# Scratch outputs of the masked row-max reductions in the attention phase: one scratch buffer per score bank, two of them placed in the FFN's finished fp8 input buffer

A Trainium2 kernel in raw Bass, reviewed for correctness before it was run.

## The reference

~~~python
import numpy as np
import jax
import jax.numpy as jnp
def _softmax(x, axis=-1):
    return jax.nn.softmax(x, axis=axis)
def _gelu(x):
    return jax.nn.gelu(x, approximate=True)
def _silu(x):
    return jax.nn.silu(x)
def _sigmoid(x):
    return jax.nn.sigmoid(x)
def _layernorm(x, axis=-1, eps=1e-05):
    m = jnp.mean(x, axis=axis, keepdims=True)
    v = jnp.var(x, axis=axis, keepdims=True)
    return (x - m) / jnp.sqrt(v + eps)
def _scatter_add(tgt, idx, src, axis=0):
    return tgt.at[idx].add(src)
def _segment_sum(src, seg, n):
    return jax.ops.segment_sum(src, seg, n)
kernel_name = 'mk_prb_d1_jaxref_r8_66ae17'
def setup_inputs(seed: int=0):
    np.random.seed(seed)
    _w = jnp.asarray
    def _L0_attn_setup():
        import jax, jax.numpy as jnp
        import numpy as np
        HIDDEN = 256
        HEADS = 16
        HEAD_DIM = HIDDEN // HEADS
        NEG = -10000000000.0
        key = jax.random.key(seed)
        k1, k2, k3 = jax.random.split(key, 3)
        x = jax.random.normal(k1, (2, 256, HIDDEN), dtype=jnp.float32)
        w_qkv = jax.random.normal(k2, (HIDDEN, 3 * HIDDEN), dtype=jnp.float32) / np.sqrt(HIDDEN)
        w_out = jax.random.normal(k3, (HIDDEN, HIDDEN), dtype=jnp.float32) / np.sqrt(HIDDEN)
        return {'x': x, 'w_qkv': w_qkv, 'w_out': w_out}
    _L0_attn_in = _L0_attn_setup()
    def _L0_ffn_setup():
        import jax, jax.numpy as jnp
        import numpy as np
        BF16 = jnp.bfloat16
        E4M3 = jnp.float8_e4m3fn
        FEATURES = 256
        HIDDEN = 1024
        B, S = (4, 256)
        def _qdot(x, w, out_dtype=BF16):
            return jnp.dot(x.astype(E4M3), w.astype(E4M3), preferred_element_type=out_dtype)
        key = jax.random.key(seed)
        k1, k2, k3 = jax.random.split(key, 3)
        x = jax.random.normal(k1, (B, S, FEATURES), dtype=BF16)
        w_gating = jax.random.normal(k2, (2, FEATURES, HIDDEN), dtype=jnp.float32) / np.sqrt(FEATURES)
        w_linear = jax.random.normal(k3, (HIDDEN, FEATURES), dtype=jnp.float32) / np.sqrt(HIDDEN)
        return {'x': x, 'w_gating': w_gating, 'w_linear': w_linear}
    _L0_ffn_in = _L0_ffn_setup()
    _d = {'L0_attn_x': _L0_attn_in['x'], 'L0_attn_w_qkv': _L0_attn_in['w_qkv'], 'L0_attn_w_out': _L0_attn_in['w_out'], 'L0_ffn_w_gating': _L0_ffn_in['w_gating'], 'L0_ffn_w_linear': _L0_ffn_in['w_linear']}
    _x0 = _d['L0_attn_x']
    _d['L0_attn_x'] = jax.random.normal(jax.random.fold_in(jax.random.key(seed), 1), (16, 256, 256), dtype=_x0.dtype)
    del _x0
    return _d
def reference(L0_attn_x, L0_attn_w_qkv, L0_attn_w_out, L0_ffn_w_gating, L0_ffn_w_linear):
    def _L0_attn_ref(x, w_qkv, w_out):
        import jax, jax.numpy as jnp
        import numpy as np
        HIDDEN = 256
        HEADS = 16
        HEAD_DIM = HIDDEN // HEADS
        NEG = -10000000000.0
        b, s, _ = x.shape
        qkv = x @ w_qkv
        qkv = qkv.reshape(b, s, 3, HEADS, HEAD_DIM)
        q, k, v = (qkv[:, :, 0], qkv[:, :, 1], qkv[:, :, 2])
        scale = jnp.sqrt(jnp.float32(HEAD_DIM)).astype(x.dtype)
        q = q / scale
        scores = jnp.einsum('bqhd,bkhd->bhqk', q, k)
        causal_mask = jnp.arange(s)[:, None] >= jnp.arange(s)[None, :]
        scores = jnp.where(causal_mask[None, None], scores, NEG)
        attn = jax.nn.softmax(scores, axis=-1)
        out = jnp.einsum('bhqk,bkhd->bqhd', attn, v).reshape(b, s, HIDDEN)
        return out @ w_out
    def _L0_ffn_ref(x, w_gating, w_linear):
        import jax, jax.numpy as jnp
        import numpy as np
        BF16 = jnp.bfloat16
        E4M3 = jnp.float8_e4m3fn
        FEATURES = 256
        HIDDEN = 1024
        B, S = (4, 256)
        def _qdot(x, w, out_dtype=BF16):
            return jnp.dot(x.astype(E4M3), w.astype(E4M3), preferred_element_type=out_dtype)
        ff_gate = _qdot(x, w_gating[0])
        gate_value = jax.nn.gelu(ff_gate)
        ff1 = _qdot(x, w_gating[1])
        activations = gate_value * ff1
        outputs = _qdot(activations, w_linear)
        return outputs
    x = L0_attn_x
    xn = _layernorm(x, axis=-1)
    x = x + _L0_attn_ref(xn, L0_attn_w_qkv, L0_attn_w_out) + _L0_ffn_ref(xn, L0_ffn_w_gating, L0_ffn_w_linear)
    return x
_drawn_inputs = setup_inputs
def setup_inputs(seed=0):
    import zlib
    import numpy as np
    out = dict(_drawn_inputs(seed))
    spreads = {}
    factors = {}
    for name, (base, spread) in spreads.items():
        noise = np.random.default_rng([zlib.crc32(name.encode()), seed]).standard_normal(out[name].shape)
        drawn = base * np.exp(spread * noise) if base else spread * noise
        out[name] = jnp.asarray(drawn.astype(out[name].dtype))
    for name, factor in factors.items():
        out[name] = (out[name] * factor).astype(out[name].dtype)
    return out
~~~

## The kernel before

This version failed with a data race:

~~~text
RaceCondition: Single-core race (core 0)
WRITE(masked) without proper synchronization with prior op WRITE(masked) which is DVE instruction #184, but this WRITE is only synchronized with DVE instructions through #183.
Prior Instruction I-1443 : DVE TENSOR_TENSOR_REDUCE_ADD_MAX wait:S[max_ready]>=2 out=[dt.bfloat16@masked_set:[[512, 128], [1, 256]], dt.float32@row_max_set+1:[[64, 128], [2, 1]]] in=[dt.float32@ps_set+2560:[[4096, 128], [1, 256]], dt.bfloat16@causal_set:[[256, 128], [1, 256]], -300000000000000000000000000000000000000, 1] isa_opcode=174 verify=True op_name=TENSOR_TENSOR_REDUCE_ADD_MAX rd1_en=True subdim=0 shape=CustomDveShape.TTSS imm2=0.0 row=1 perf_max=0 stateful=False 
Current Instruction I-1446 : DVE TENSOR_TENSOR_REDUCE_ADD_MAX wait:S[max_ready]>=3 out=[dt.bfloat16@masked_set:[[512, 128], [1, 256]], dt.float32@row_max_set+5:[[64, 128], [2, 1]]] in=[dt.float32@ps_set+1536:[[4096, 128], [1, 256]], dt.bfloat16@causal_set:[[256, 128], [1, 256]], -300000000000000000000000000000000000000, 1] isa_opcode=174 verify=True op_name=TENSOR_TENSOR_REDUCE_ADD_MAX rd1_en=True subdim=0 shape=CustomDveShape.TTSS imm2=0.0 row=1 perf_max=0 stateful=False 
~~~

Parts that the change does not touch are left out, as marked.

~~~python
from contextlib import ExitStack
import concourse.bass as bass
from concourse import mybir
F32 = mybir.dt.float32
F32R = mybir.dt.float32r
BF16 = mybir.dt.bfloat16
FP8 = mybir.dt.float8e4
ALU = mybir.AluOpType
ACT = mybir.ActivationFunctionType
AXIS_X = mybir.AxisListType.X
P = 128
EPS = 1e-5
MASKED = -1e30
def attention_ffn(nc, x, w_qkv, w_out, w_gating, w_linear, out):
    B, S, D = x.shape
    H = 16
    DH = D // H
    HID = w_linear.shape[0]
    KD = D // P
    TILES = B * S // P
    CT = 4
    C = CT * P
    CHUNKS = TILES // CT
    J = HID // P
    QT = S // P
    HG = 4
    PAIRS = H // 2
    UNITS = 6
    GROUPS = 4
    LAST = B - 1
    NB = 4
    ROW = P // 2 - 1
    WARM_UP = 30
    Q_SCALE = DH ** -0.5
    QLO, QHI, KHI, KLO = range(4)
    x_tiles = x.rearrange("b (t p) d -> p (b t) d", p=P)
    out_tiles = out.rearrange("b (t p) d -> b p t d", p=P)
    xt_store = nc.dram_tensor("xt_store", (B, P, 2 * KD, S), F32, kind="Internal").ap()
    ctx = ExitStack()
    with ctx:
        def sb(name, shape, dt):
            return ctx.enter_context(nc.sbuf_tensor(name, shape, dt))
        def sem(name):
            return ctx.enter_context(nc.semaphore(name))
        xres = sb("xres", [P, TILES, D], F32)
        stack = [sb(f"stack{i}", [P, PAIRS, QT, 2, P], F32R) for i in range(NB)]
        arena = sb("arena", [P, UNITS, 2, 512], F32)
        wg_raw = arena[:, :, :, :].rearrange("p n e b -> p (n e b)")[:, 0:2 * KD * HID].rearrange("p (g k n) -> p g k n", g=2, k=KD)
        wl_raw = arena[:, :, :, :].rearrange("p n e b -> p (n e b)")[:, 2 * KD * HID:2 * KD * HID + J * D].rearrange("p (j n) -> p j n", j=J)
        w_raw = sb("w_raw", [P, KD, 4 * D], F32)
        wq_part = sb("wq_part", [P, 2, KD, 4 * D], F32R)
        wg8 = sb("wg8", [P, 2, KD, HID], FP8)
        wl8 = sb("wl8", [P, J, D], FP8)
        xn = sb("xn", [P, CT, D], F32)
        xt_part = sb("xt_part", [P, 2, KD, C], F32R)
        x8 = sb("x8", [P, 2, KD, C], FP8)
        gate = sb("gate", [P, 2, C], BF16)
        act8 = sb("act8", [P, 2, J, C], FP8)
        ffn = sb("ffn", [P, 2, 2, D], BF16)
        stats = sb("stats", [P, CT, 6], F32)
        mean_var = sb("mean_var", [P, CT, 2], F32)
        var_eps = sb("var_eps", [P, CT], F32)
        rstd = sb("rstd", [P, CT], F32)
        minus_half = sb("minus_half", [P, CT], F32)
        ident = sb("ident", [P, P], F32)
        pick = sb("pick", [P, 2, P], BF16)
        above = sb("above", [P, P // 2], BF16)
        xs = [sb(f"xs{i}", [P, 2, KD, S], F32R) for i in range(2)]
        qk_part = sb("qk_part", [P, 2, QT, 4, P], F32R)
        spare = qk_part[0:2 * DH, 0, 0, :, :].bitcast(F32).rearrange("p (t a) s -> p t a s", a=2)
        v_aug = [sb(f"v_aug{i}", [P, QT, H, 2 * DH], F32) for i in range(3)]
        row_max = sb("row_max", [P, 2, 32], F32)
        max_rows = sb("max_rows", [P, 2, 32], F32)
        y = [w_raw[:, 0, i * QT * D:(i + 1) * QT * D].rearrange("p (t d) -> p t d", t=QT) for i in range(2)]
        causal = sb("causal", [P, QT, P], BF16)
        masked = sb("masked", [P, 2, 2 * P], BF16)
        r_den = sb("r_den", [P, H], F32)
        o_by_q = xn[:, 0:2, :].rearrange("p t s -> p (t s)")
        ot_raw = xn[:, 2:4, :]
        o_norm = w_raw[:, 1, 0:S]
        ot_part = [xt_part[:, :, :, i * S:(i + 1) * S] for i in range(2)]
        ps = ctx.enter_context(nc.psum_tensor("ps", [P, 8, 512], F32))
        gate_ps, up_ps, xt_ps = [ps[:, i, :] for i in (0, 1)], [ps[:, i, :] for i in (2, 3)], [ps[:, i, :] for i in (4, 5)]
        max_ps, misc = ps[:, 3:6, :], ps[:, 6:8, :]
        down_ps = [misc[:, 0, :], misc[:, 1, :]]
        x0_in = [sem(f"x0_in{i}") for i in range(2)]
        x_in = [sem(f"x_in{i}") for i in range(CHUNKS - 1)]
        wg_in = [sem(f"wg_in{i}") for i in range(2)]
        wl_in, wq_in = sem("wl_in"), sem("wq_in")
        wg_cast = [sem(f"wg_cast{i}") for i in range(2)]
        wl_cast, wq_scaled, wq_hi_done, wq_split = sem("wl_cast"), sem("wq_scaled"), sem("wq_hi_done"), sem("wq_split")
        const_step, consts = sem("const_step"), sem("consts")
        stats_step, stats_done, eps_added, rstd_done, xn_done = sem("stats_step"), sem("stats_done"), sem("eps_added"), sem("rstd_done"), sem("xn_done")
        xn_by_pool = sem("xn_by_pool")
        xt_ready, xt_hi, x8_done, xt_lo, xt_stored = sem("xt_ready"), sem("xt_hi"), sem("x8_done"), sem("xt_lo"), sem("xt_stored")
        gate_ready, up_ready, gelu_done, act_done = sem("gate_ready"), sem("up_ready"), sem("gelu_done"), sem("act_done")
        down_ready, ffn_done, residual_done = sem("down_ready"), sem("ffn_done"), sem("residual_done")
        xs_in = [sem(f"xs_in{i}") for i in range(2)]
        qk_ready = [sem(f"qk_ready{i}") for i in range(2)]
        qk_hi = [sem(f"qk_hi{i}") for i in range(2)]
        qk_lo = [sem(f"qk_lo{i}") for i in range(2)]
        v_ones, spare_made, stack_spare = sem("v_ones"), sem("spare_made"), sem("stack_spare")
        v_ready, v_done = sem("v_ready"), sem("v_done")
        stacked = [sem(f"stacked{i}") for i in range(2)]
        max_ready, max_done, max_cleared = sem("max_ready"), sem("max_done"), sem("max_cleared")
        max_turned = [sem(f"max_turned{i}") for i in range(2)]
        max_in = [sem(f"max_in{i}") for i in range(2)]
        exp_ready, exp_done = sem("exp_ready"), sem("exp_done")
        p_masked = [sem(f"p_masked{i}") for i in range(2)]
        pv_ready, o_by_q_done = sem("pv_ready"), sem("o_by_q_done")
        den_done, o_norm_done = sem("den_done"), sem("o_norm_done")
        ot_ready, ot_hi, ot_lo, ot_used = sem("ot_ready"), sem("ot_hi"), sem("ot_lo"), sem("ot_used")
        y_copied, y_done, y_summed = sem("y_copied"), sem("y_done"), sem("y_summed")
        y_stored = [sem(f"y_stored{i}") for i in range(2)]
        block = ctx.enter_context(nc.Block())
        def turn_places(c):
            return (5, 5) if c == 0 else (4, 6) if c == 1 else (3, 5)
        def qk_bank(b, u):
            return ps[:, 4 + (u + b) % 2, :] if b < 2 else misc[:, u, :]
        def v_bank(b):
            return ps[:, 4, :] if b == 0 else misc[:, 0 if b == 2 else 1, :]
        def by_head(w, which):
            return w.rearrange("p (g j u d) -> p g u d j", g=2, u=2, d=DH) if which < 2 else w
        def by_row(w, which):
            return w.rearrange("p (g u d j) -> p g u d j", g=2, u=2, d=DH) if which < 2 else w
        def settled(eng):
            eng.nop(nofuse=True)
        def has(b):
            return 0 <= b < B
        def turned(b, c):
            return 2 * b + c + 1
        def pv_bank(b, c):
            if 2 * b + c == 2 * LAST + 1:
                return ps[:, 5, :]
            return misc[:, 1 if 2 * b + c >= 2 * LAST - 1 else 0, :]
        def out_bank(b):
            return ps[:, 3, :] if b == LAST else ps[:, 4, :] if b == LAST - 1 else misc[:, 0, :]
        def exp_banks(b, ii):
            return ps[:, 3:6, :] if b == LAST and ii == 0 else ps[:, 0:3, :]
        @block.sync
        def _(sp):
            def load_x(c, n, done):
                sp.dma_start(xres[:, c * CT:(c + n) * CT, :], x_tiles[:, c * CT:(c + n) * CT, :]).then_inc(done, 16)
            for i in range(2):
                half = slice(i * CT // 2, (i + 1) * CT // 2)
                sp.dma_start(xres[:, half, :], x_tiles[:, half, :]).then_inc(x0_in[i], 16)
            def load_wg(i):
                half = slice(i * HID // 2, (i + 1) * HID // 2)
                sp.dma_start(wg_raw[:, :, :, half].rearrange("p g k n -> p (g k) n"),
                             w_gating.rearrange("g (k p) n -> p (g k) n", p=P)[:, :, half]).then_inc(wg_in[i], 16)
            load_wg(0)
            load_x(1, 1, x_in[0])
            load_wg(1)
            sp.dma_start(wl_raw, w_linear.rearrange("(j p) n -> p j n", p=P)).then_inc(wl_in, 16)
            load_x(2, 1, x_in[1])
            load_x(3, 1, x_in[2])
            def store_xt(c):
                sp.wait_ge(xt_lo, KD * (c + 1))
                for i in range(C // S):
                    sp.dma_start(xt_store[bass.ds(c * (C // S) + i, 1)].rearrange("b p k s -> (b p) k s"),
                                 xt_part[:, :, :, i * S:(i + 1) * S].rearrange("p a k s -> p (a k) s").bitcast(F32)
                                 ).then_inc(xt_stored, 16)
            store_xt(0)
            sp.dma_start(w_raw[:, :, 0:3 * D], w_qkv.rearrange("(k p) n -> p k n", p=P)).then_inc(wq_in, 16)
            sp.dma_start(w_raw[:, :, 3 * D:4 * D], w_out.rearrange("(k p) n -> p k n", p=P)).then_inc(wq_in, 16)
            load_x(4, 1, x_in[3])
            def load_ahead(c):
                if c + 4 < CHUNKS:
                    load_x(c + 4, 1, x_in[c + 3])
                if c == 2:
                    sp.wait_ge(spare_made, 1)
                if c >= 2:
                    sp.dma_start(stack[c - 2][3:P:4, :, :, :, :].rearrange("p j t a s -> p j (t a s)").bitcast(F32),
                                 qk_part[0:2 * DH, 0, 0, :, :].bitcast(F32).rearrange("p a s -> p (a s)").unsqueeze(1).broadcast_to([2 * DH, PAIRS, 2 * S])
                                 ).then_inc(stack_spare, 16)
            for c in range(1, CHUNKS - 2):
                store_xt(c)
                load_ahead(c)
            def load_xs(b):
                if b >= 2:
                    sp.wait_ge(v_ready, b - 1)
                if b == 2:
                    sp.wait_ge(xt_stored, 16 * B)
                sp.dma_start(xs[b % 2][:, :, :, :].rearrange("p a k s -> p (a k) s").bitcast(F32),
                             xt_store[b]).then_inc(xs_in[b % 2], 16)
            def fill_stack(b, g):
                sp.wait_ge(qk_lo[g], b + 1)
                if b >= NB:
                    sp.wait_ge(exp_ready, 2 * (GROUPS * (b - NB) + 2 * (g + 1)))
                half = slice(4 * g, 4 * g + 4)
                for slot, parts in enumerate((slice(QHI, KLO), slice(QHI, KLO + 1, 2), slice(QLO, KLO, 2))):
                    sp.dma_start(stack[b % NB][slot:P:4, half, :, :, :].bitcast(F32),
                                 qk_part[:, g, :, parts, :].bitcast(F32)).then_inc(stacked[g], 16)
            def place_max(b, c):
                sp.wait_ge(max_turned[c], b + 1)
                for i in range(P // 32):
                    sp.dma_start(stack[b % NB][ROW:P:64, 4 * c:4 * c + 4, :, 0, 32 * i:32 * (i + 1)].bitcast(F32),
                                 max_rows[32 * i:32 * i + 2 * PAIRS, c, :]).then_inc(max_in[c], 16)
            def store_y(b):
                sp.wait_ge(*((y_summed, b - LAST + 3) if b >= LAST - 2 else (y_done, b + 1)))
                sp.dma_start(out_tiles[b], y[b % 2][:, :, :]).then_inc(y_stored[b % 2], 16)
            sp.wait_ge(xt_stored, 16 * (B - 4))
            load_xs(0)
            load_xs(1)
            store_xt(CHUNKS - 2)
            store_xt(CHUNKS - 1)
            sp.wait_ge(stack_spare, 16 * NB)
            for g in range(2):
                fill_stack(0, g)
            load_xs(2)
            for g in range(2):
                fill_stack(1, g)
            for s in range(B + 3):
                if has(s - 1) and s < B:
                    place_max(s - 1, 1)
                if s >= 1 and has(s + 1):
                    fill_stack(s + 1, 0)
                    fill_stack(s + 1, 1)
                if has(s):
                    place_max(s, 0)
                if s == LAST:
                    place_max(s, 1)
                if has(s + 3):
                    load_xs(s + 3)
                if has(s - 3):
                    store_y(s - 3)
            for i in range(2):
                sp.wait_ge(y_stored[i], 16 * (B // 2))
        @block.gpsimd
        def _(pool):
            chain = [0]
# ... lines 232 to 312 left out
            for i in range(2):
                add_ffn(CHUNKS - 1, i)
            def mask(b, c, ii):
                h = GROUPS * b + 2 * c + ii
                pool.wait_ge(exp_done, 2 * h + 1)
                width = 2 * P if ii else P
                diag = arena[:, 3 * c + 2 * ii, :, :].rearrange("p e (h q) -> p (e h) q", q=width)[:, :, 0:P]
                nc.gpsimd.affine_select(diag, diag, pattern=[[0, 1024 // width], [1, P]], compare_op=ALU.is_ge, fill=0.0,
                                        base=0, channel_multiplier=-1).then_inc(p_masked[c], 1)
                pool.wait_ge(exp_done, 2 * h + 2)
                diag = arena[:, 3 * c + 1, ii, :].rearrange("p (h q) -> p h q", q=2 * P)[:, :, 0:P]
                nc.gpsimd.affine_select(diag, diag, pattern=[[0, 2], [1, P]], compare_op=ALU.is_ge, fill=0.0,
                                        base=0, channel_multiplier=-1).then_inc(p_masked[c], 1)
            def split_ot(b, c):
                pool.wait_ge(ot_hi, 2 * b + c + 1)
                nc.gpsimd.tensor_tensor(ot_part[b % 2][:, 1, c, :], ot_raw[:, c, :], ot_part[b % 2][:, 0, c, :].bitcast(F32),
                                        ALU.subtract).then_inc(ot_lo, 1)
            def add_x(b):
                pool.wait_ge(y_copied, b + 1)
                nc.gpsimd.tensor_tensor(y[b % 2][:, :, :], y[b % 2][:, :, :], xres[:, b * QT:(b + 1) * QT, :], ALU.add).then_inc(y_done, 1)
            mask(0, 0, 0)
            mask(0, 0, 1)
            mask(0, 1, 0)
            for s in range(2, B):
                mask(s - 2, 1, 1)
                mask(s - 1, 0, 0)
                mask(s - 1, 0, 1)
                if s == LAST:
                    split_ot(s - 2, 0)
                    mask(s - 1, 1, 0)
                    split_ot(s - 2, 1)
                    continue
                if has(s - 3):
                    add_x(s - 3)
                mask(s - 1, 1, 0)
                split_ot(s - 2, 0)
                split_ot(s - 2, 1)
            mask(LAST - 1, 1, 1)
            mask(LAST, 0, 0)
            add_x(LAST - 3)
            mask(LAST, 0, 1)
            mask(LAST, 1, 0)
            mask(LAST, 1, 1)
            split_ot(LAST, 0)
        @block.vector
        def _(dve):
            def tile(c, i):
                return xres[:, bass.ds(c * CT + i, 1), :].rearrange("p a d -> p (a d)")
            def find_stats(c, i):
                if c == 0 and i % 2 == 0:
                    dve.wait_ge(x0_in[i // 2], 16)
                elif i == 0:
                    dve.wait_ge(x_in[c - 1], 16)
                ins = nc.vector.bn_stats(stats[:, i, :], tile(c, i))
                if i == CT - 1:
                    ins.then_inc(stats_step, 1)
            def aggregate(c):
                dve.wait_ge(stats_step, c + 1)
                settled(dve)
                for i in range(CT):
                    last = nc.vector.bn_aggr(mean_var[:, i, :], stats[:, i, :])
                last.then_inc(stats_done, 1)
            def normalize(c, i):
                if i == 0:
                    dve.wait_ge(rstd_done, c + 1)
                    if c != 0:
                        dve.wait_ge(xt_ready, KD * c)
                ins = nc.vector.tensor_scalar(xn[:, i, :], tile(c, i), mean_var[:, i, 0:1], rstd[:, i:i + 1],
                                              ALU.subtract, ALU.mult)
                if i == (1 if 1 <= c <= 2 else CT - 1):
                    ins.then_inc(xn_done, 1)
            def split_xt(c, k):
                dve.wait_ge(xt_hi, KD * c + k + 1)
                nc.vector.tensor_tensor(xt_part[:, 1, k, :], xt_ps[k][:], xt_part[:, 0, k, :].bitcast(F32),
                                        ALU.subtract).then_inc(xt_lo, 1)
            nc.vector.memset(row_max[:, :, :], 0.0).then_inc(max_cleared, 1)
            for i in range(2):
                nc.vector.memset(v_aug[i][:, :, :, :], 1.0).then_inc(v_ones, 1)
            for i in range(CT):
                find_stats(0, i)
            aggregate(0)
            for i in range(CT):
                normalize(0, i)
            dve.wait_ge(wg_in[0], 16)
            for i in range(2):
                part = slice(i * HID // 4, (i + 1) * HID // 4)
                nc.vector.tensor_copy(wg8[:, :, :, part], wg_raw[:, :, :, part], saturate=False).then_inc(wg_cast[0], 1)
            for i in range(CT):
                find_stats(1, i)
            def split_qk(b, g):
                dve.wait_ge(qk_hi[g], b + 1)
                nc.vector.tensor_tensor(qk_part[:, g, :, QLO:KLO + 1:3, :], qk_bank(b, g).rearrange("p (a t s) -> p t a s", a=2, t=QT),
                                        qk_part[:, g, :, QHI:KLO, :].bitcast(F32), ALU.subtract).then_inc(qk_lo[g], 1)
            def multiply(c, j):
                dve.wait_ge(gelu_done, J * c + j + 1)
                dve.wait_ge(up_ready, J * c + j + 1)
                settled(dve)
                nc.vector.tensor_tensor(act8[:, c % 2, j, :], up_ps[j % 2][:], gate[:, j % 2, :], ALU.mult, saturate=False).then_inc(act_done, 1)
            for j in range(J):
                multiply(0, j)
                if j == 0:
                    aggregate(1)
                if j == 1:
                    dve.wait_ge(wg_in[1], 16)
                    half = slice(HID // 2, HID)
                    nc.vector.tensor_copy(wg8[:, 1, :, half], wg_raw[:, 1, :, half], saturate=False).then_inc(wg_cast[1], 1)
                if j in (2, 3):
                    split_xt(0, j - 2)
                    normalize(1, j - 2)
                if j >= J - 2:
                    for i in range(2):
                        find_stats(2, 2 * (j - J + 2) + i)
            aggregate(2)
            for j in range(J):
                multiply(1, j)
                if j in (0, 1):
                    split_xt(1, j)
                if j == 2:
                    for i in range(2):
                        normalize(2, i)
                if 3 <= j <= 4:
                    for i in range(2):
                        find_stats(3, 2 * (j - 3) + i)
                if j == 5:
                    aggregate(3)
                if j == 6:
                    split_xt(2, 0)
                if j == 7:
                    normalize(3, 0)
            split_xt(2, 1)
            for c in range(2, CHUNKS):
                for j in range(J):
                    multiply(c, j)
                    if c + 1 < CHUNKS and j <= 1:
                        for i in (((1, 2), (3,)) if c == 2 else ((2,), (3,)))[j]:
                            normalize(c + 1, i)
                    if c + 2 < CHUNKS and j in (2, 3):
                        for i in range(2):
                            find_stats(c + 2, 2 * (j - 2) + i)
                    if c + 2 < CHUNKS and j == 4:
                        aggregate(c + 2)
                    if c + 1 < CHUNKS and j in (4, 6):
                        split_xt(c + 1, j // 2 - 2)
                    if c + 2 < CHUNKS and j >= 6:
                        normalize(c + 2, j - 6)
                    if c == CHUNKS - 1 and j in (1, 3):
                        split_qk(0, j // 2)
            for g in range(2):
                split_qk(1, g)
            def find_max(b, c, ii):
                g = GROUPS * b + 2 * c + ii
                dve.wait_ge(max_ready, 2 * g + 1)
                to = row_max[:, c, 0:2 * PAIRS].rearrange("p (u h t) -> p t u h", t=QT, u=2)
                def masked_max(bank, i, u, h):
                    return nc.vector.tensor_tensor_reduce(
                        masked[:, i, :], max_ps[:, bank, i * 2 * P:(i + 1) * 2 * P],
                        causal[:, :, :].rearrange("p a k -> p (a k)"), 1.0, -3e38,
                        ALU.add, ALU.max, to[:, 1, u, h:h + 1])
                if ii == 0:
                    last = nc.vector.tensor_reduce(to[:, 0, :, :], max_ps[:, 0:2, :].rearrange("p e (h k) -> p e h k", k=P),
                                                   axis=AXIS_X, op=ALU.max)
                else:
                    for u in range(2):
                        for i in range(2):
                            last = masked_max(u, i, u, 2 + i)
                last.then_inc(max_done, 1)
                dve.wait_ge(max_ready, 2 * g + 2)
                for i in range(2):
                    last = masked_max(2, i, ii, i)
                last.then_inc(max_done, 1)
            def turn_max(b, c):
                dve.wait_ge(max_done, 2 * (GROUPS * b + 2 * (c + 1)))
                if b == 0:
                    dve.wait_ge(max_cleared, 1)
                if b >= 1:
                    dve.wait_ge(max_in[c], 64 * b)
                nc.vector.transpose(max_rows[:, c, :], row_max[:, c, :]).then_inc(max_turned[c], 1)
            def o_to_rows(b, c):
                dve.wait_ge(pv_ready, 2 * b + c + 1)
                nc.vector.transpose(o_by_q, pv_bank(b, c)).then_inc(o_by_q_done, 1)
            def normalize_o(b, c):
                done = 2 * b + c + 1
                o = o_by_q.rearrange("p (k e) -> p k e", e=2 * DH)
                dve.wait_ge(o_by_q_done, done)
                nc.vector.reciprocal(r_den[:, :], o[:, :, DH]).then_inc(den_done, 1)
                dve.wait_ge(den_done, done)
                nc.vector.tensor_tensor(o_norm[:, :].rearrange("p (k u d) -> p u k d", u=2, d=DH),
                                        o.rearrange("p (u k) e -> p u k e", u=2)[:, :, :, 0:DH],
                                        r_den[:, :].rearrange("p (u k) -> p u k", u=2).unsqueeze(3).broadcast_to([P, 2, S // 32, DH]),
                                        ALU.mult).then_inc(o_norm_done, 1)
                dve.wait_ge(o_norm_done, done)
                if b >= 1:
                    dve.wait_ge(ot_lo, done - 2)
                nc.vector.transpose(ot_raw[:, c, :], o_norm[:, :]).then_inc(ot_ready, 1)
            def round_o(b, c):
                dve.wait_ge(ot_ready, 2 * b + c + 1)
                dve.wait_ge(ot_lo, 2 * b + c)
                dve.wait_ge(ot_used, 2 * b + c - 3)
                nc.vector.tensor_copy(ot_part[b % 2][:, 0, c, :], ot_raw[:, c, :]).then_inc(ot_hi, 1)
            def split_o(b, c):
                dve.wait_ge(ot_hi, 2 * b + c + 1)
                dve.wait_ge(ot_lo, 2 * b + c)
                nc.vector.tensor_tensor(ot_part[b % 2][:, 1, c, :], ot_raw[:, c, :], ot_part[b % 2][:, 0, c, :].bitcast(F32),
                                        ALU.subtract).then_inc(ot_lo, 1)
            def sum_y(b):
                dve.wait_ge(ot_used, 2 * b + 2)
                dve.wait_ge(y_stored[b % 2], 16 * (b // 2))
                nc.vector.tensor_tensor(y[b % 2][:, :, :], out_bank(b).rearrange("p (t d) -> p t d", t=QT),
                                        xres[:, b * QT:(b + 1) * QT, :], ALU.add).then_inc(y_summed, 1)
            find_max(0, 0, 0)
            find_max(0, 0, 1)
            turn_max(0, 0)
            find_max(0, 1, 0)
            split_qk(2, 0)
            find_max(0, 1, 1)
            turn_max(0, 1)
            find_max(1, 0, 0)
            split_qk(2, 1)
            find_max(1, 0, 1)
            turn_max(1, 0)
            find_max(1, 1, 0)
            find_max(1, 1, 1)
            turn_max(1, 1)
            for s in range(2, B):
                o_to_rows(s - 2, 0)
                find_max(s, 0, 0)
                normalize_o(s - 2, 0)
                if has(s + 1):
                    split_qk(s + 1, 0)
                    split_qk(s + 1, 1)
                find_max(s, 0, 1)
                turn_max(s, 0)
                o_to_rows(s - 2, 1)
                find_max(s, 1, 0)
                normalize_o(s - 2, 1)
                find_max(s, 1, 1)
                turn_max(s, 1)
            for c in range(2):
                o_to_rows(LAST - 1, c)
                normalize_o(LAST - 1, c)
                round_o(LAST - 1, c)
                split_o(LAST - 1, c)
            o_to_rows(LAST, 0)
            normalize_o(LAST, 0)
            sum_y(LAST - 2)
            o_to_rows(LAST, 1)
            normalize_o(LAST, 1)
            split_o(LAST, 1)
            sum_y(LAST - 1)
            sum_y(LAST)
        @block.scalar
        def _(act):
            def cast_x(c, k):
                act.wait_ge(xt_ready, KD * c + k + 1)
                settled(act)
                nc.scalar.copy(x8[:, c % 2, k, :], xt_ps[k][:], saturate=False).then_inc(x8_done, 1)
            def round_xt(c, k):
                if c >= 1 and k == 0:
                    act.wait_ge(xt_stored, 16 * (C // S) * c)
                nc.scalar.copy(xt_part[:, 0, k, :], xt_ps[k][:]).then_inc(xt_hi, 1)
            def gelu(c, j):
                act.wait_ge(gate_ready, J * c + j + 1)
                if J * c + j >= 2:
                    act.wait_ge(act_done, J * c + j - 1)
                nc.scalar.activation(gate[:, j % 2, :], gate_ps[j % 2][:], ACT.Gelu_apprx_tanh).then_inc(gelu_done, 1)
            def copy_ffn(c, i):
                act.wait_ge(down_ready, 2 * c + i + 1)
                if c >= 1:
                    act.wait_ge(residual_done, 2 * c + i - 1)
                nc.scalar.copy(ffn[:, i], down_ps[i].rearrange("p (t d) -> p t d", t=2)).then_inc(ffn_done, 1)
            def round_wq(i):
                if i == 0:
                    act.wait_ge(wq_scaled, 1)
                cols = slice(i * D, (i + 1) * D)
                for k in range(KD):
                    last = nc.scalar.copy(by_row(wq_part[:, 0, k, cols], i), by_head(w_raw[:, k, cols], i))
                last.then_inc(wq_hi_done, 1)
            def copy_qk(b, g):
                act.wait_ge(qk_ready[g], b + 1)
                if b == 0:
                    act.wait_ge(stack_spare, 16 * NB)
                if b >= 1:
                    act.wait_ge(stacked[g], 48 * b)
                made = qk_bank(b, g).rearrange("p (a t s) -> p t a s", a=2, t=QT)
                nc.scalar.copy(qk_part[:, g, :, QHI:KLO, :], made).then_inc(qk_hi[g], 1)
            def evacuate_v(b):
                act.wait_ge(v_ready, b + 1)
                if b < 3:
                    act.wait_ge(v_ones, 3)
                else:
                    act.wait_ge(pv_ready, 2 * (b - 2))
                nc.scalar.copy(v_aug[b % 3][:, :, :, 0:DH], v_bank(b).rearrange("p (t h d) -> p t h d", t=QT, h=H)).then_inc(v_done, 1)
            def exponent(b, c, ii):
                h = GROUPS * b + 2 * c + ii
                act.wait_ge(exp_ready, 2 * h + 1)
                if b >= 1 and ii == 0:
                    act.wait_ge(pv_ready, 2 * (b - 1) + c + 1)
                nc.scalar.activation(arena[:, 3 * c + 2 * ii, :, :], exp_banks(b, ii)[:, 0:2, :], ACT.Exp).then_inc(exp_done, 1)
                act.wait_ge(exp_ready, 2 * h + 2)
                nc.scalar.activation(arena[:, 3 * c + 1, ii, :], exp_banks(b, ii)[:, 2, :], ACT.Exp).then_inc(exp_done, 1)
            def round_ot(b, c):
                act.wait_ge(ot_ready, 2 * b + c + 1)
                if b == 0:
                    act.wait_ge(xt_stored, 16 * B)
                else:
                    if b >= 2:
                        act.wait_ge(ot_used, 2 * b + c - 3)
                nc.scalar.copy(ot_part[b % 2][:, 0, c, :], ot_raw[:, c, :]).then_inc(ot_hi, 1)
            def copy_y(b):
                act.wait_ge(ot_used, 2 * b + 2)
                if b >= 2:
# ... lines 624 to 704 left out
        def _(pe):
# ... lines 706 to 723 left out
            def gate_up(c, j):
# ... lines 725 to 733 left out
                for k in range(KD):
                    last = nc.tensor.matmul(gate_ps[j % 2][:], wg8[:, 0, k, j * P:(j + 1) * P], x8[:, c % 2, k, :],
                                            start=(k == 0), stop=(k == KD - 1))
                last.then_inc(gate_ready, 1)
# ... lines 738 to 740 left out
                for k in range(KD):
                    last = nc.tensor.matmul(up_ps[j % 2][:], wg8[:, 1, k, j * P:(j + 1) * P], x8[:, c % 2, k, :],
                                            start=(k == 0), stop=(k == KD - 1))
                last.then_inc(up_ready, 1)
# ... lines 745 to 758 left out
            TERMS = [(a, z, kt) for a, z in ((0, 0), (0, 1), (1, 0)) for kt in range(KD)]
# ... lines 760 to 796 left out
            for piece in range(J // 2):
                down(CHUNKS - 1, piece)
            def put_mask(bank, rows, i):
                first = 64 * i
                nc.tensor.matmul(max_ps[:, bank, :].rearrange("p (h k) -> p h k", k=P)[:, :, first:first + 64],
                                 pick[rows, i, :], above[rows, :].unsqueeze(1).broadcast_to([64, 4, 64]),
                                 start=(i == 0), stop=False, skip_group_check=True)
            def scores(maxima, exps):
                if maxima:
# ... lines 806 to 817 left out
                    for i in range(heads):
                        for u in range(2):
                            rows = slice(64 * u, 64 * u + ROW)
                            last = nc.tensor.matmul(max_ps[:, u, i * width:(i + 1) * width],
                                                    st[rows, 4 * c + 4 - heads + i, ii, 0, :],
                                                    st[rows, 4 * c + 4 - heads + i, 0:width // P, 1, :],
# ... lines 824 to 850 left out
                for i in range(2):
                    cols = slice(i * S, (i + 1) * S)
                    if maxima:
                        rows = slice(64 * ii, 64 * ii + ROW)
                        last_max = nc.tensor.matmul(max_ps[:, 2, cols], st[rows, 4 * c + i, 1, 0, :], st[rows, 4 * c + i, :, 1, :],
                                                    start=True, stop=True)
                    if exps:
# ... lines 858 to 962 left out
_INS = ["L0_attn_x", "L0_attn_w_qkv", "L0_attn_w_out", "L0_ffn_w_gating", "L0_ffn_w_linear"]
_OUTS = [((16, 256, 256), "float32")]
def kernel(**inputs):
# ... lines 966 to 971 left out
    for name in _INS:
        a = _np.ascontiguousarray(inputs[name])
        arrays[f"in_{name}_dram"] = a
        args.append(nc.dram_tensor(f"in_{name}_dram", a.shape, _mybir.dt.from_np(a.dtype), kind="ExternalInput").ap())
    for i, (shape, dtype) in enumerate(_OUTS):
        dt = _mybir.dt.from_np(_np.dtype(dtype))
        args.append(nc.dram_tensor(f"out_{i}_dram", shape, dt, kind="ExternalOutput").ap())
# ... lines 979 to 983 left out
~~~

## The change

The row maximum of the masked scores comes from `tensor_tensor_reduce`, which must also write its elementwise result somewhere, although only the accumulated maximum is used. The change gives each of the three `max_ps` banks its own scratch output, so a reduction never writes bytes that a reduction from another bank has just written. SBUF is nearly full, so the scratch for banks 0 and 1 is a bf16 view of the two halves of `x8`, which is idle once the FFN's gate and up matmuls are done. Bank 2 keeps the dedicated `masked` tensor.

~~~diff
--- before.py
+++ after.py
@@ -72,9 +72,9 @@
         row_max = sb("row_max", [P, 2, 32], F32)
         max_rows = sb("max_rows", [P, 2, 32], F32)
         y = [w_raw[:, 0, i * QT * D:(i + 1) * QT * D].rearrange("p (t d) -> p t d", t=QT) for i in range(2)]
         causal = sb("causal", [P, QT, P], BF16)
-        masked = sb("masked", [P, 2, 2 * P], BF16)
+        masked = [x8[:, i, :, :].rearrange("p k s -> p (k s)").bitcast(BF16).rearrange("p (h k) -> p h k", h=2) for i in range(2)] + [sb("masked", [P, 2, 2 * P], BF16)]
         r_den = sb("r_den", [P, H], F32)
         o_by_q = xn[:, 0:2, :].rearrange("p t s -> p (t s)")
         ot_raw = xn[:, 2:4, :]
         o_norm = w_raw[:, 1, 0:S]
@@ -464,9 +464,9 @@
                 dve.wait_ge(max_ready, 2 * g + 1)
                 to = row_max[:, c, 0:2 * PAIRS].rearrange("p (u h t) -> p t u h", t=QT, u=2)
                 def masked_max(bank, i, u, h):
                     return nc.vector.tensor_tensor_reduce(
-                        masked[:, i, :], max_ps[:, bank, i * 2 * P:(i + 1) * 2 * P],
+                        masked[bank][:, i, :], max_ps[:, bank, i * 2 * P:(i + 1) * 2 * P],
                         causal[:, :, :].rearrange("p a k -> p (a k)"), 1.0, -3e38,
                         ALU.add, ALU.max, to[:, 1, u, h:h + 1])
                 if ii == 0:
                     last = nc.vector.tensor_reduce(to[:, 0, :, :], max_ps[:, 0:2, :].rearrange("p e (h k) -> p e h k", k=P),
~~~

## The check

The check is the build for the chip, then a run in the instruction-level simulator with its race detector on. The run must end, and the outputs must be finite and agree with the reference within bounds. The ways it can end:

A. it passes
B. a data race: two accesses to the same memory (SBUF, PSUM or DRAM) that nothing orders, a PSUM bank conflict among them
C. a semaphore race: a wait that different increments can meet, or an increment or clear that is not ordered with a wait and can change what the wait sees
D. deadlock or hang: instructions wait on each other for ever, whether the build finds the cycle, the simulator stops, or the run times out
E. NaN or inf turns up in an output or on the way
F. wrong values: finite, but they differ from the reference by more than the check allows
G. a read of memory that was never written or still holds another tile's data, or an access out of bounds
H. the build refuses the kernel: no space, an operand or instruction that the hardware rules do not allow, or a check of the builder such as low-precision accumulation
I. the chip stops the program with an error

## The review, before the run

**The race being addressed.** The prior write is `masked_max(2, 0, …)` of `find_max(0,0,0)`, and the current one is `masked_max(0, 0, …)` of `find_max(0,0,1)`. Both wrote `masked[:, 0, :]`. The second waits for `max_ready>=3`, whose matmuls had waited only for the first `max_done` (#183). The detector wants an order even between two Vector writes. The Trainium skill's VectorE page says that the DRAIN does not make a same-engine read-after-write safe.

**Writes inside one `find_max`.** With `ii == 1` the targets are `masked[0][:,0]`, `[0][:,1]`, `[1][:,0]`, `[1][:,1]`, `[2][:,0]`, `[2][:,1]`. All are disjoint. With `ii == 0` only `masked[2]` is written.

**Bank 2 scratch, g to g+1.**
- At g the last write carries `max_done` = 2g+2.
- At g+1 the write waits for `max_ready >= 2g+4`.
- The PE may refill bank 2 only after `max_done >= 2g+2`, or the PSUM bank itself would race.
- That wait is in omitted lines. The old report fits it, since sync through #183 is exactly `max_done >= 1` for banks 0 and 1.

**Banks 0 and 1 scratch, g to g+2.** The next write waits for `max_ready >= 2g+5`. The PE's refill of those banks at g+2 implies `max_done >= 2g+3`, which comes later in Vector order than both writes at g. Ordered.

**`x8` handover.** This place deserves the least trust.
- Readers: the gate and up matmuls read `x8[:, c % 2, k, :]`, so chunk 6 uses half 0 and chunk 7 uses half 1. The last up matmul of c=7, j=7 brings `up_ready` to 64.
- `multiply(7,7)` waits `dve.wait_ge(up_ready, J * c + j + 1)`, which is 64, before any `find_max`. In-order PE completion covers the gate reads and chunk 6.
- Writers: ScalarE's `cast_x` precedes those matmuls through `x8_done`, so that write-after-write is ordered transitively.
- Nothing shown in the attention phase reads `x8`. The reused buffers there are `xn`, `xt_part`, `w_raw` and `arena`.

**Shape and alignment.** Each half is KD·C = 2·512 fp8 bytes, or 512 bf16, or `[2, 256]`. This matches the `[P, 256]` inputs. The halves start 1024 bytes apart, so bf16 alignment holds. `x8` is declared before `masked`. The other visible `bitcast` calls keep the element size; this one goes from one byte to two over a contiguous merged dimension. A refusal there is the main build risk.

**Space.** The listed tensors total about 212,336 bytes per partition, against about 212,992 usable (the Trainium skill's SBUF page). The change adds no allocation, while a separate 2 KiB scratch would not have fitted.

**`row_max`.**
- The columns are distinct: `to[:,0]` for the reduce, `to[:,1,ii,i]` for bank 2, `to[:,1,u,2+i]` for banks 0 and 1.
- `turn_max(0,0)` reads it, and `find_max(1,0,0)` overwrites it after `max_ready >= 9`. That implies `max_done >= 7`, which is incremented after the transpose. For c=1, `max_ready >= 13` implies 11, also after its transpose.
- `turn_max` waits for 2·(4b+2(c+1)), which is exactly the increments made by then.

**`max_rows`.** Four DMAs of 16 make 64 per batch, matching `64 * b`.

**Causal operand.** The earlier run executed the first reductions with `causal` and reported neither a race nor an unwritten read.

**Hang.** No wait or increment changes, and each `find_max` still adds two to `max_done`.

**Values.** The scratch is never read. The accumulated maximum and its seed are unchanged. The masked part of the diagonal blocks is zeroed after the exponential by `affine_select`, so the maximum mainly sets the shift.

**Tail.** `ot_hi` and `ot_lo` have several incrementing engines, but `round_o`, `split_o` and `split_ot` wait on exact running counts. `sum_y(13)` waits `y_stored[1] >= 96`, the six earlier odd stores.

What remains open is the omitted PE waits, the size-changing view, and code past the old stopping point.

Chances: A 75%, B 9%, C 2%, D 2%, E 1%, F 4%, G 1%, H 5%, I 1%.

Forecast: A

## The result

The version passed the check. It also gave the right result on a Trainium2 chip.

## Why

**What the earlier run decides.** The report names two Vector writes. The prior one reads `ps_set+2560`, which is bank 5 of `ps` and so bank 2 of `max_ps`. Its maximum goes to `row_max_set+1`, so it is `masked_max(2, 0, …)` of `find_max(0, 0, 0)`. The current one reads `ps_set+1536`, bank 0 of `max_ps`, and is the first reduction of `find_max(0, 0, 1)`. Both wrote `masked[:, 0, :]`. The current one waits for `max_ready>=3` and is ordered only through #183, one instruction short of #184.

The change alters only where the elementwise result lands. No wait, increment or matmul moved, and the version then passed. Those two runs together tie the race to the shared scratch.

**Why one scratch per bank is enough.** With `masked[bank][:, i, :]`, a reduction's scratch follows its PSUM source: bank and half `i`. The matmul that refills a bank must already follow the last Vector read of that bank. The write that read it came from the same instruction, so the ordering that protects PSUM also covers the scratch.

- For bank 2, the write at trip g+1 waits for `max_ready` 2g+4. The refill must follow `max_done` 2g+2, which is set on the last bank 2 reduction of trip g.
- Banks 0 and 1 take masked reductions only when `ii` is 1. The next ones, at g+2, wait for 2g+5. Their refill must follow `max_done` 2g+3, later in Vector order than the writes at g.

**A slip that would have broken it.** Giving only bank 2 its own scratch would not have been enough. In one `find_max` with `ii` equal to 1, the loop over `u` and `i` writes `masked[0]` and then `masked[1]` with no wait between them. One buffer for both would put two unordered writes on the same bytes, the kind of pair the report names (not run).

**Taking over `x8`.** Its last readers are the gate and up matmuls of chunks 6 (half 0) and 7 (half 1). `multiply(7, 7)` executes `dve.wait_ge(up_ready, J * c + j + 1)` with the value 64, before any `find_max`. The casts that filled `x8` precede those matmuls.

The choice of host matters. `ffn` has the same 2048 bytes per partition, but GpSimd still adds its last part with `add_ffn(CHUNKS - 1, i)`, and no printed Vector wait names `residual_done`. Scratch placed there would lack a printed order (not run).

**Shape and space.** Half of `x8` is 2·512 bytes, or 512 bf16 values, viewed as `[2, 256]`. The build accepted the view from one-byte to two-byte elements. The listed tensors come to 212,336 bytes per partition, so two more buffers of 1024 bytes would exceed the roughly 212,992 usable.

**Values.** Nothing reads the scratch. Only the accumulated maximum goes on, to its own `row_max` column, and the result agreed with the reference.

**Not settled.** The matmul-side waits on `max_done` are in lines left out. The pass is consistent with the counts above but does not print them.

## On a chip

The simulator pass shows order for the instruction streams as built, while on the chip a missed PSUM order may show up as a status error or wrong data, which the Trainium skill's PSUM page says can depend on how the accesses overlap. The chip run gave the right result. Whether the old unordered scratch writes would have done harm on the chip is shown by nothing here: no chip run of the old version is reported, and nothing reads those bytes.

## The review in hindsight

The forecast was right. The deciding step was to list the writes inside one `find_max` as "All are disjoint" and then follow each scratch across trips with numbers, so that the refill of its bank orders it. The check of `up_ready` at 64 before any `find_max` closed the takeover of `x8`.

One argument was weaker than it reads. On the bank 2 wait the review says "The old report fits it, since sync through #183 is exactly `max_done >= 1` for banks 0 and 1". That sync belongs to the refill of banks 0 and 1 and says nothing about bank 2. What supports the bank 2 wait is that its refill would otherwise race with the Vector reads, and now the pass.

The review also did not point out that in the old code the `u` equal to 0 and `u` equal to 1 reductions already shared bytes within one wait. That is the reason one buffer for banks 0 and 1 and another for bank 2 would have been too few.

## What to carry to other kernels

An output that nobody reads still needs an order: the race detector reported two Vector writes to the same scratch, one instruction outside what the wait covered. When an instruction drains a PSUM bank and must also write scratch, consider tying the scratch to the part of the bank it drains, so that the order that guards the refill can guard the scratch too, and check that no second instruction writes the same scratch between two refills. When scratch is laid over a finished buffer, find the wait with its final count that follows the buffer's last reader, and check the bytes and dtype of the view.
